# A change to a kernel

A Trainium2 kernel in Tile. Each change is traced through the code before it is run; then its result is given, and at the end why.

## The inputs

From the reference program:

~~~python
kernel_name = 'mk_recurrent_d2_jaxref_r4_2f8faf'
~~~

The reference program's inputs, by name, type and shape:

~~~text
L0_attn_x: float32 [2, 2048, 256]
L0_attn_qkv_w: float32 [256, 768]
L0_attn_qkv_b: float32 [768]
L0_attn_rq_w: float32 [256, 64]
L0_attn_rq_b: float32 [64]
L0_attn_rkv_w: float32 [256, 128]
L0_attn_rkv_b: float32 [128]
L0_attn_rout_w: float32 [64, 256]
L0_attn_rout_b: float32 [256]
L0_attn_out_w: float32 [256, 256]
L0_attn_out_b: float32 [256]
L0_attn_gl_w: float32 [16, 1]
L0_attn_gr_w: float32 [16, 1]
L0_ffn_Wr: float32 [8, 256]
L0_ffn_W1: float32 [8, 256, 1024]
L0_ffn_b1: float32 [8, 1024]
L0_ffn_Wo: float32 [1024, 256]
L0_ffn_bo: float32 [256]
L0_ffn_gamma: float32 [256]
L0_ffn_beta: float32 [256]
L1_attn_ln1_g: float32 [256]
L1_attn_ln1_b: float32 [256]
L1_attn_w_qkv: float32 [256, 768]
L1_attn_b_qkv: float32 [768]
L1_attn_w_out: float32 [256, 256]
L1_attn_b_out: float32 [256]
L1_attn_ln2_g: float32 [256]
L1_attn_ln2_b: float32 [256]
L1_attn_w1: float32 [256, 1024]
L1_attn_b1: float32 [1024]
L1_attn_w2: float32 [1024, 256]
L1_attn_b2: float32 [256]
L1_ffn_wqkv: float32 [2, 256, 1536]
L1_ffn_q_scale: float32 [2, 64]
L1_ffn_k_scale: float32 [2, 64]
L1_ffn_wo: float32 [2, 512, 256]
L1_ffn_ln_g: float32 [2, 256]
L1_ffn_ln_b: float32 [2, 256]
L1_ffn_w1: float32 [2, 256, 1364]
L1_ffn_b1: float32 [2, 1364]
L1_ffn_w2: float32 [2, 682, 256]
L1_ffn_b2: float32 [2, 256]
~~~

## The kernel

This version passes the check below. Parts that the changes do not touch are left out, as marked.

~~~python
from contextlib import ExitStack
import concourse.bass as bass
import concourse.tile as tile
from concourse import mybir
from concourse._compat import with_exitstack
F32 = mybir.dt.float32
AF = mybir.ActivationFunctionType
ALU = mybir.AluOpType
AX = mybir.AxisListType
P = 128
B, S, D = 2, 2048, 256
NT = B * S // P
TPB = S // P
GT = 4
GW = GT * P
NG = NT // GT
GPB = NG // B
E, FF = 8, 1024
I32 = mybir.dt.int32
FT = NT + E - 1
DH, INNER, HID = 64, 512, 682
HC = 6
BIG = 1e30
CAP = 1e29
# ... lines 25 to 36 stand in the diff
    cst = sb(const, [P, io["cst"].shape[1]], "cst")
    nc.sync.dma_start(cst, io["cst"])
    ident = cst[:, 0:128]
    mask_a = cst[:, 128:320], cst[:, 320:512]
    mask_c, mask_d, mask_lat = cst[:, 512:640], cst[:, 640:832], cst[:, 832:960]
    desc = cst[:, 960:968]
    before = cst[:, 968:1096]
    starts = cst[:, 1096 : 1096 + NT]
    places = cst[:, 1096 + NT : 1096 + NT + FT]
    cols = sb(const, io["cols"].shape, "cols")
    nc.sync.dma_start(cols, io["cols"])
    nhalf = sb(const, [P, 16], "nhalf")
# ... lines 49 to 55 stand in the diff
        else:
# ... lines 57 to 62 stand in the diff
        for i, pieces in enumerate(tiles):
            st = sb(pool, [P, 2, 6], "ln_st", 2)
            for j, piece in enumerate(pieces):
                nc.vector.bn_stats(st[:, j, :], piece)
            nc.vector.bn_aggr(mv[:, i, :], st[:, 0 : len(pieces), :].rearrange("p a b -> p (a b)"))
        rs = sb(pool, [P, GT], "ln_rs", 3)
        nc.gpsimd.tensor_scalar(rs[:, 0:n], mv[:, 0:n, 1], eps, 1.0, ALU.add, ALU.mult)
        nc.gpsimd.tensor_tensor(rs[:, 0:n], rs[:, 0:n], nhalf[:, 0:n], ALU.pow)
        return mv, rs
    def normalize(out, in_, mv, rs, i):
        nc.vector.tensor_scalar(out, in_, mv[:, i, 0:1], rs[:, i : i + 1], ALU.subtract, ALU.mult)
    def transposed(out, tiles, scale=None, shift=None):
        for c in range(2):
            tp = bank("tp")
            for t in range(GT):
                nc.tensor.transpose(tp[:, t * P : (t + 1) * P], tiles(t, c), ident)
            if scale is None:
                copy(c, out[:, c, :], tp)
            elif c:
# ... lines 82 to 87 stand in the diff
        def push(self, weigh, collect):
            got = weigh()
            self.flush()
            self.last = lambda: collect(got)
        def flush(self):
            if self.last is not None:
                last, self.last = self.last, None
                last()
    def soften(pr, sc, mask, mn):
        nc.vector.tensor_tensor_reduce(pr, sc, mask, 1.0, CAP, ALU.add, ALU.min, mn)
    def weigh16(pool, q, kT, bi, nk, mask, strips, zs, blk):
        banks = [bank("s") for _ in strips]
        k0 = P + 64 * (bi - nk + 1)
        for v in range(2):
            for sc, s in zip(banks, strips):
                nc.tensor.matmul(
                    sc[:, 192 * v : 192 * v + 64 * nk],
                    lhsT=q[32 * s : 32 * s + 32, v, bi, :, :].rearrange("p e q -> p (e q)"),
                    rhs=kT[32 * s : 32 * s + 32, v, k0 : k0 + 64 * nk],
# ... lines 107 to 109 left out
        prs = []
# ... lines 111 to 128 left out
    def turned(pool, prs):
        pts = []
        for pr in prs:
            nk = pr.shape[1]
            tp = bank("tp")
            for k in range(nk):
                nc.tensor.transpose(
                    tp[:, k * P : (k + 1) * P], pr[:, k, :, :].rearrange("p v j -> p (v j)"), ident
                )
            pt = sb(pool, [P, nk, P], "pt", 4)
            copies[0] += 1
            copy(copies[0], pt.rearrange("p k q -> p (k q)"), tp[:, 0 : nk * P])
            pts.append(pt)
        return pts
    def collect16(pool, prs, strips, acc, blk, nk, vs):
        pts = turned(pool, prs)
# ... lines 145 to 156 left out
    def divided(pool, acc, zs, guard):
# ... lines 158 to 163 left out
        tp = bank("tp").rearrange("p (v b n) -> p v b n", v=2, b=2)
# ... lines 165 to 197 left out
        mm = bank("s")[:, 0 : 2 * P].rearrange("p (b n) -> p b n", b=2)
# ... lines 199 to 218 left out
    def project_out(pool, o, w):
        tp = bank("tp")
        for b in range(2):
            nc.tensor.transpose(tp[:, b * P : (b + 1) * P], o[:, b, :], ident)
        oT = sb(pool, [P, 2, 2, 64], "oT")
        nc.scalar.copy(oT.rearrange("p e b q -> p b e q"), tp[:, 0 : 2 * P].rearrange("p (b e q) -> p b e q", b=2, e=2))
        mm = bank("s")[:, 0:D]
        for e in range(2):
            nc.tensor.matmul(
                mm, lhsT=oT[:, e, :, :].rearrange("p b q -> p (b q)"), rhs=w[:, e, :], start=(e == 0), stop=(e == 1)
            )
        return mm
    def load_halves(pool, name):
        n = io[name].shape[-1]
# ... lines 233 to 236 left out
    def load_rows(pool, name):
        t = sb(pool, [P, io[name].shape[-1]], name, 1)
        nc.sync.dma_start(t, io[name].to_broadcast([P, io[name].shape[-1]]))
        return t
    xin = io["L0_attn_x"].rearrange("b (n p) d -> p (b n) d", p=P)
# ... lines 242 to 247 stand in the diff
    Wo = sb(l0, [P, FF // P, D], "Wo")
    xsort = dram.tile([FT * P, D], F32, name="xsort")
    ysort = dram.tile([FT * P, D], F32, name="ysort")
    wr = sb(l0, [P, 2, E], "wr")
    nc.sync.dma_start(wr, io["WrT"].rearrange("(k p) e -> p k e", p=P))
    bo_ = load_rows(l0, "rows_b")
    bo, gamma, beta = (bo_[:, 256 * i : 256 * (i + 1)] for i in range(3))
    def prep(g):
        xg = xn[:, g * GT : (g + 1) * GT, :]
        nc.sync.dma_start(xg, xin[:, g * GT : (g + 1) * GT, :])
        mv, rs = ln_stats(l0, [[xg[:, t, :]] for t in range(GT)], 1e-5)
        for t in range(GT):
            normalize(xg[:, t, :], xg[:, t, :], mv, rs, t)
        xT = xTa[:, :, g * GW : (g + 1) * GW]
        transposed(xT, lambda t, c: xg[:, t, c * P : (c + 1) * P])
        lg = bank("s")[:, 0 : GT * E].rearrange("p (t e) -> p t e", t=GT)
# ... lines 264 to 275 left out
    def route():
# ... lines 277 to 281 left out
        total = bank("s")[:, 0 : NT * E]
        nc.tensor.matmul(total, lhsT=ones, rhs=flat, start=True, stop=True)
# ... lines 284 to 297 left out
        tiles = sb(l0, [P, E], "tiles")
# ... lines 299 to 311 left out
        at = sb(l0, [P, NT], "at")
# ... lines 313 to 327 left out
    def expert_input(i, exi):
        e = nc.sync.value_load(exi[0:1, i : i + 1], min_val=0, max_val=E - 1)
        w = sb(pm, [P, 2 * FF + FF // P], "w1", 3)
        nc.sync.dma_start(w, io["W1b"][bass.ds(e, 1), :, :].rearrange("o p n -> p (o n)"))
        xs = sb(pm, [P, D], "xs", 3)
        nc.sync.dma_start(xs, xsort[i * P : (i + 1) * P, :])
        tp = bank("tp")
# ... lines 335 to 360 left out
        mm = bank("acc")
# ... lines 362 to 366 left out
    def combine(g, ati):
# ... lines 368 to 370 left out
        for t in range(GT):
            y = sb(pm, [P, D], "yt", 4)
            nc.gpsimd.indirect_dma_start(
                y, None, ysort, bass.IndirectOffsetOnAxis(ap=ati[:, g * GT + t : g * GT + t + 1], axis=0)
# ... lines 375 to 377 left out
        mv, rs = ln_stats(l0, [[xb[:, t, :]] for t in range(GT)], 1e-12)
        for t in range(GT):
            y = xb[:, t, :]
            normalize(y, y, mv, rs, t)
            nc.vector.tensor_tensor(y, y, gamma, ALU.mult)
            nc.vector.tensor_tensor(y, y, beta, ALU.add)
        nc.scalar.activation(xb, xb, AF.Silu)
# ... lines 385 to 390 stand in the diff
    ):
        zero = sb(wa, [P, D], "zero")
        nc.vector.memset(zero, 0.0)
        prep(0)
        wqkv = sb(wa, [P, 2, 3 * D], "wqkv")
        nc.sync.dma_start(wqkv, io["L0_attn_qkv_w"].rearrange("(k p) n -> p k n", p=P))
# ... lines 397 to 410 left out
        nc.vector.tensor_scalar(brq[:, 0:1], cc("a_brq", p=64), cc("even", p=64), None, ALU.mult)
# ... lines 412 to 417 left out
        pipe = Pipe()
        kT = v_prev = pooled = rk = None
        for g in range(NG):
            gi = g % GPB
            xT = xTa[:, :, g * GW : (g + 1) * GW]
            q = sb(pa, [P, 2, 2 * GT, 2, 64], "q", 2)
            k_prev, kT = kT, sb(pa, [P, 2, P + GW], "kT")
# ... lines 425 to 466 left out
            for t in range(GT):
                n = gi * GT + t
                v_cur = project_v(pa, xT, wqkv, bv, t)
                acc = [None, None]
                def start(acc=acc):
                    if acc[0] is None:
                        acc[:] = sums()
                    return acc
                zs = sb(pa, [P, 2, 2, 4], "zs", 3)
                for blk in range(2):
                    b = 2 * n + blk
                    nk = min(3, b + 1)
                    keys = [(v_prev, 0), (v_prev, 1), (v_cur, 0), (v_cur, 1)][blk : blk + 3][3 - nk :]
                    vs = [vt[:, h, :] for vt, h in keys]
                    for strips in ((0, 1), (2, 3)):
                        pipe.push(
# ... lines 483 to 485 left out
                            lambda prs, strips=strips, blk=blk, nk=nk, vs=vs, start=start: collect16(
# ... lines 487 to 489 left out
                def weigh_latent(t=t, n=n, rq=rq, rk=rk):
# ... lines 491 to 503 left out
                    for v in range(2):
                        for blk in range(2):
                            at = 64 - 2 * (2 * n + blk)
# ... lines 507 to 575 left out
                v_prev = v_cur
        pipe.flush()
    pm = l0_ctx.enter_context(tc.tile_pool(name="pm", bufs=1, side="right"))
    ahead = expert_input(0, exi)
    last = None
    for i in range(FT):
        it = expert_first(*ahead)
        if i + 1 < FT:
            ahead = expert_input(i + 1, exi)
# ... lines 585 to 588 left out
    wd = ctx.enter_context(tc.tile_pool(name="wd", bufs=1, side="left"))
    def load_wd(l):
        wqkv = sb(wd, [P, 2, 3 * INNER], "d_wqkv")
# ... lines 592 to 594 left out
        w1 = sb(wd, [P, 2, 2, HC * P], "d_w1")
# ... lines 596 to 598 left out
        w2 = sb(wd, [P, HC, D], "d_w2")
# ... lines 600 to 606 left out
    gres = ctx.enter_context(tc.tile_pool(name="gres", bufs=1, side="right"))
    G = sb(gres, [P, NT, D], "G")
    with tc.tile_pool(name="pd", bufs=2, side="left") as pd:
        base = sb(pd, [P, TPB, 4, 32], "base", 1)
        nc.sync.dma_start(base, io["rot"].rearrange("(n p) a d -> p n a d", p=P))
        def shift(x, xs, xs_next):
            h = x[:, :, P:D]
            nc.sync.dma_start(xs[1:113, :, :], h[0:112, :, :])
            nc.sync.dma_start(xs[113:128, :, :], h[112:127, :, :])
            nc.sync.dma_start(xs[0:1, 1:GT, :], h[127:128, 0 : GT - 1, :])
            if xs_next is not None:
                nc.sync.dma_start(xs_next[0:1, 0, :], h[127:128, GT - 1, :])
        for l in range(2):
            wqkv, wo, w1, w2 = wd0 if l == 0 else load_wd(1)
            rows = sb(pd, [P, D + 128], "rows_d", 1)
            nc.sync.dma_start(rows, io["rows_d"][l : l + 1, :].to_broadcast([P, D + 128]))
            b2 = rows[:, 0:D]
            w = rows[:, D : D + 128].rearrange("p (a h d) -> p a h d", a=2, h=2)
            rw = sb(pd, [P, 4, 2, 32], "rw", 1)
# ... lines 626 to 630 left out
            def weigh64(qT, kT, blk, nk):
                banks = [bank("s") for _ in range(2)]
                k0 = P + 64 * (blk - nk + 1)
                for w in range(2):
                    for e in range(2):
                        for u in range(2):
                            nc.tensor.matmul(
                                banks[u][64 * e : 64 * e + 64, 192 * w : 192 * w + 64 * nk],
                                lhsT=qT[head64(u), 2 * w + e, 64 * blk : 64 * blk + 64],
                                rhs=kT[head64(u), 2 * w + e, k0 : k0 + 64 * nk],
                                start=True,
                                stop=True,
                            )
                prs = []
                for sc in banks:
                    pr = sb(pd, [P, nk, 2, 64], "pr", 4)
                    mn = sb(pd, [P, 2], "mn", 6)
                    for w in range(2):
                        soften(
                            pr[:, :, w, :],
                            sc[:, 192 * w : 192 * w + 64 * nk].rearrange("p (k j) -> p k j", j=64),
                            mask_d[:, 192 - 64 * nk :].rearrange("p (k j) -> p k j", j=64),
                            mn[:, w : w + 1],
                        )
                    for w in range(2):
                        p = pr[:, :, w, :]
# ... lines 657 to 664 stand in the diff
                            for e in range(2):
                                nc.tensor.matmul(
                                    acc[w][64 * e : 64 * e + 64, blk, u, :],
                                    lhsT=pts[u][64 * w : 64 * w + 64, k, 64 * e : 64 * e + 64],
                                    rhs=vs[k][64 * w : 64 * w + 64, 2 * e + u, :],
# ... lines 670 to 723 stand in the diff
                        i = 2 * u + b
# ... lines 725 to 737 stand in the diff
                        mm[:, 0:D],
                        lhsT=oT[:, c // 2, c % 2, :, :].rearrange("p b q -> p (b q)"),
                        rhs=wo[:, c, :],
# ... lines 741 to 859 stand in the diff
        nc.sync.dma_start(cw_out, io["c_out_w"].rearrange("(k p) n -> p k n", p=P))
        w1 = sb(wd, [P, 2, 4 * D], "d_w1")
        nc.sync.dma_start(w1, io["L1_attn_w1"].rearrange("(k p) n -> p k n", p=P))
        w2 = sb(wd, [P, 8, D], "d_w2")
        nc.sync.dma_start(w2, io["L1_attn_w2"].rearrange("(k p) n -> p k n", p=P))
    with tc.tile_pool(name="pc", bufs=2, side="left") as pc:
        rows = load_rows(pc, "rows_c")
        bout, b2 = rows[:, 0:256], rows[:, 256:512]
        bv = load_halves(pc, "halves_c")
        bq = masked_biases(pc, "c_bq")
# ... lines 870 to 877 stand in the diff
                normalize(h2[:, t, :], y[:, t, :], mv, rs, t)
            h2T = sb(pc, [P, 2, GW], "h2T", 1)
            transposed(h2T, lambda t, c: h2[:, t, c * P : (c + 1) * P], "c_ln2_g", "c_ln2_b")
            m1 = sb(pc, [P, 8, GW], "m1", 1)
            for c in range(8):
                mm = bank("s")
                for k in range(2):
                    nc.tensor.matmul(
                        mm, lhsT=w1[:, k, c * P : (c + 1) * P], rhs=h2T[:, k, :], start=(k == 0), stop=(k == 1)
                    )
                nc.scalar.activation(m1[:, c, :], mm, AF.Gelu, bias=cc("c_b1", c))
            out = sb(pc, [P, GT, D], "out", 1)
            for t in range(GT):
                nc.gpsimd.tensor_tensor(y[:, t, :], y[:, t, :], b2, ALU.add)
                mm = bank("s")
                for c in range(8):
                    nc.tensor.matmul(
                        mm[:, 0:D], lhsT=m1[:, c, t * P : (t + 1) * P], rhs=w2[:, c, :], start=(c == 0), stop=(c == 7)
                    )
                nc.vector.tensor_tensor(out[:, t, :], mm[:, 0:D], y[:, t, :], ALU.add)
                nc.gpsimd.tensor_tensor(out[:, t, :], out[:, t, :], G[:, g * GT + t, :], ALU.mult)
                nc.gpsimd.tensor_tensor(out[:, t, :], out[:, t, :], rg[:, t, :], ALU.add)
            nc.sync.dma_start(yout[:, g * GT : (g + 1) * GT, :], out)
        pipe = Pipe()
# ... lines 902 to 908 stand in the diff
                normalize(x[:, t, :], rg[:, t, :], mv, rs, t)
            h = sb(pc, [P, GT, D], "h", 2)
            mv, rs = ln_stats(pc, [[x[:, t, :]] for t in range(GT)], 1e-5)
            for t in range(GT):
                normalize(h[:, t, :], x[:, t, :], mv, rs, t)
            hT = sb(pc, [P, 2, GW], "hT", 1)
            transposed(hT, lambda t, c: h[:, t, c * P : (c + 1) * P], "c_ln1_g", "c_ln1_b")
            q = sb(pc, [P, 2, 2 * GT, 2, 64], "q", 2)
            k_prev, kT = kT, sb(pc, [P, 2, P + GW], "kT")
            if gi:
                nc.gpsimd.tensor_copy(kT[:, :, 64:P], k_prev[:, :, GW + 64 :])
            else:
                nc.gpsimd.memset(kT[:, :, 64:P], 0.0)
                v_prev = zero_v
            project_qk(hT, cw_qkv, q, kT, bq, "c_bk")
            y = sb(pc, [P, GT, D], "y", 2)
            for t in range(GT):
                nc.gpsimd.tensor_tensor(x[:, t, :], x[:, t, :], bout, ALU.add)
                v_cur = project_v(pc, hT, cw_qkv, bv, t)
                acc = [None, None]
                def start(acc=acc):
                    if acc[0] is None:
# ... lines 931 to 942 stand in the diff
                        def collect(prs, strips=strips, blk=blk, vs=vs, start=start, finish=finish):
                            acc = start()
                            collect16(pc, prs, strips, acc, blk, 2, vs)
                            if blk and strips[0]:
                                finish(acc)
                        pipe.push(
                            lambda q=q, kT=kT, bi=2 * t + blk, strips=strips, zs=zs, blk=blk: weigh16(
                                pc, q, kT, bi, 2, mask_c, strips, zs, blk
                            ),
                            collect,
                        )
                v_prev = v_cur
        pipe.flush()
def _constants():
# ... lines 957 to 974 left out
    base = (half + f(0.4 * DH)) / f(1.4 * DH)
    power = (t - f(S // 2)) / f(64.0)
    scale = base[None, :] ** power[:, None]
# ... lines 978 to 985 left out
def _layout(a):
# ... lines 987 to 989 left out
    w1 = a["L0_ffn_W1"].reshape(E, 2, P, FF).transpose(0, 2, 1, 3).reshape(E, P, 2 * FF)
# ... lines 991 to 993 left out
    w1 = np.zeros((2, D, 2, HC * P), np.float32)
    w1[..., :HID] = a["L1_ffn_w1"].reshape(2, D, 2, HID)
    d["d_w1"] = w1.reshape(2, D, 2 * HC * P)
    w2 = np.zeros((2, HC * P, D), np.float32)
# ... lines 998 to 1067 left out
~~~

## The check

Each version is built for the chip and then run in the instruction-level simulator with its race detector on. The run must end, and the outputs must be finite and agree with the reference within bounds. A version can fail by a data race, a semaphore race, a deadlock, NaN or inf, wrong values, a read of memory that it has not written, or a refusal by the build. The simulator fills memory that was never written with NaN and refuses most reads of bytes that still belong to an earlier tile. Tile gives a tile its slot at its first write; tiles of one tag take their slots in the order in which the code first writes them, while other ready work may be reordered; a deadlock over slots is found when the kernel is built.

## Change 1, to the kernel above

~~~diff
--- before.py
+++ after.py
@@ -25,12 +25,12 @@
 @with_exitstack
 def kernel_body(ctx: ExitStack, tc: tile.TileContext, io: dict, col: dict):
     nc = tc.nc
+    ordered = {e.engine for e in (nc.tensor, nc.vector, nc.scalar, nc.gpsimd)}
     PS = bass.MemoryType.PSUM
     def sb(pool, shape, tag, bufs=None):
         kw = {} if bufs is None else {"bufs": bufs}
         return pool.tile(list(shape), F32, name=tag, tag=tag, **kw)
     const = ctx.enter_context(tc.tile_pool(name="const", bufs=1, side="left"))
-    res = ctx.enter_context(tc.tile_pool(name="res", bufs=1, side="left"))
     ps = ctx.enter_context(tc.tile_pool(name="ps", bufs=2, space=PS))
     def bank(tag):
         return ps.tile([P, 512], F32, name=tag, tag=tag, bufs=4 if tag == "s" else 2)
@@ -49,7 +49,8 @@
     nc.vector.memset(nhalf, -0.5)
     def cc(name, i=0, p=P):
         return cols[0:p, col[name] + i : col[name] + i + 1]
-    R = sb(res, [P, NT, D], "R")
+    rmem = ctx.enter_context(tc.tile_pool(name="rmem", bufs=1, space=bass.MemoryType.DRAM))
+    rows_r = rmem.tile([B * S, D], F32, name="rows_r").rearrange("(n p) d -> p n d", p=P)
     def copy(i, out, in_):
         if i % 2:
             nc.scalar.copy(out, in_)
@@ -57,6 +58,15 @@
             nc.vector.tensor_copy(out, in_)
     def bc(ap, axis, shape):
         return ap.unsqueeze(axis).to_broadcast(list(shape))
+    def ln_moments(pool, mv, i, pieces):
+        st = sb(pool, [P, 2, 6], "ln_st", 2)
+        for j, piece in enumerate(pieces):
+            nc.vector.bn_stats(st[:, j, :], piece)
+        nc.vector.bn_aggr(mv[:, i, :], st[:, 0 : len(pieces), :].rearrange("p a b -> p (a b)"))
+    def ln_rsqrt(rs, mv, eps):
+        n = mv.shape[1]
+        nc.gpsimd.tensor_scalar(rs, mv[:, :, 1], eps, 1.0, ALU.add, ALU.mult)
+        nc.gpsimd.tensor_tensor(rs, rs, nhalf[:, 0:n], ALU.pow)
     def ln_stats(pool, tiles, eps):
         n = len(tiles)
         mv = sb(pool, [P, GT, 2], "ln_mv", 3)
@@ -82,6 +92,15 @@
                 nc.scalar.activation(out[:, c, :], tp, AF.Identity, bias=cc(shift, c), scale=cc(scale, c))
             else:
                 nc.vector.tensor_scalar(out[:, c, :], tp, cc(scale, c), cc(shift, c), ALU.mult, ALU.add)
+    def in_turn(*lanes):
+        order = []
+        for i, (a, b, lane) in enumerate(lanes):
+            total, at = sum(w for w, _ in lane), 0.0
+            for w, do in lane:
+                order.append((a + (b - a) * (at + w / 2) / total, i, len(order), do))
+                at += w
+        for _, _, _, do in sorted(order, key=lambda x: x[:3]):
+            do()
     class Pipe:
         def __init__(self):
             self.last = None
@@ -242,6 +261,7 @@
     l0_ctx = ExitStack()
     l0 = l0_ctx.enter_context(tc.tile_pool(name="l0", bufs=1, side="right"))
     dram = l0_ctx.enter_context(tc.tile_pool(name="dram", bufs=1, space=bass.MemoryType.DRAM))
+    R = sb(l0, [P, NT, D], "R")
     xn = sb(l0, [P, NT, D], "xn")
     xTa = sb(l0, [P, 2, B * S], "xTa")
     oh = sb(l0, [P, NT, E], "oh")
@@ -385,6 +405,7 @@
         rg = R[:, g * GT : (g + 1) * GT, :]
         nc.vector.tensor_tensor(rg, rg, xb, ALU.mult)
         nc.vector.tensor_tensor(rg, rg, x, ALU.add)
+        nc.sync.dma_start(rows_r[:, g * GT : (g + 1) * GT, :], rg)
     with (
         tc.tile_pool(name="wa", bufs=1, side="left") as wa,
         tc.tile_pool(name="pa", bufs=2, side="left") as pa,
@@ -657,8 +678,7 @@
                         nc.scalar.activation(p, p, AF.Exp, bias=mn[:, w : w + 1], scale=-1.0)
                     prs.append(pr)
                 return prs
-            def collect64(prs, acc, blk, vs):
-                pts = turned(pd, prs)
+            def collect64(pts, acc, blk, vs):
                 for u in range(2):
                     for k in range(len(vs)):
                         for w in range(2):
@@ -670,54 +690,167 @@
                                     start=(k == 0),
                                     stop=(k == len(vs) - 1),
                                 )
-            shifted = [None, None]
-            pipe = Pipe()
-            def feed_forward(g, x1):
-                gg = G[:, g * GT : (g + 1) * GT, :]
-                more = g % GPB < GPB - 1
-                xs = shifted[1]
-                shifted[1] = sb(pd, [P, GT, P], "xs_b") if more else None
-                shift(x1, xs, shifted[1])
-                mv, rs = ln_stats(pd, [[x1[:, t, 0:P], xs[:, t, :]] for t in range(GT)], 1e-5)
-                h2 = sb(pd, [P, GT, P], "h2", 1)
-                for t in range(GT):
-                    normalize(h2[:, t, :], x1[:, t, 0:P], mv, rs, t)
-                    normalize(xs[:, t, :], xs[:, t, :], mv, rs, t)
-                h2T = sb(pd, [P, 2, GW], "h2T", 1)
-                transposed(h2T, lambda t, c: xs[:, t, :] if c else h2[:, t, :], f"d_lg{l}", f"d_lb{l}")
-                u = sb(pd, [P, HC, GW], "u", 1)
-                for c in range(HC):
-                    ga = []
-                    for a in (1, 0):
-                        mm = bank("s")
+            shifted = {}
+            heads, x1s, tiles, scores, turns, accs, outs = {}, {}, {}, {}, {}, {}, {}
+            def shifted_rows(what, g):
+                if (what, g) not in shifted:
+                    xs = shifted[what, g] = sb(pd, [P, GT, P], what)
+                    if g % GPB == 0:
+                        nc.gpsimd.memset(xs[0:1, 0, :], 0.0)
+                return shifted[what, g]
+            def shift_group(what, g, x):
+                xs = shifted_rows(what, g)
+                shift(x, xs, shifted_rows(what, g + 1) if g % GPB < GPB - 1 else None)
+            def head(g):
+                x = G[:, g * GT : (g + 1) * GT, :]
+                lane = []
+                if l == 0:
+                    mv = sb(pd, [P, GT, 2], "h_mv", 2)
+                    rs = sb(pd, [P, GT], "h_rs", 2)
+                    lane.append((0.1, lambda: nc.sync.dma_start(x, rows_r[:, g * GT : (g + 1) * GT, :])))
+                    lane.append((2, lambda: None))
+                    for t in range(GT):
+                        lane.append((1, lambda t=t: ln_moments(pd, mv, t, [x[:, t, :]])))
+                    lane.append((1, lambda: ln_rsqrt(rs, mv, 1e-5)))
+                    lane.append((1, lambda: None))
+                    for t in range(GT):
+                        lane.append((1, lambda t=t: normalize(x[:, t, :], x[:, t, :], mv, rs, t)))
+                lane.append((0.1, lambda: shift_group("xs_a", g, x)))
+                def turn(c):
+                    if g not in heads:
+                        heads[g] = sb(pd, [P, 2, GW], "hT")
+                    tp = bank("tp")
+                    for t in range(GT):
+                        nc.tensor.transpose(
+                            tp[:, t * P : (t + 1) * P], shifted["xs_a", g][:, t, :] if c else x[:, t, 0:P], ident
+                        )
+                    copy(c, heads[g][:, c, :], tp)
+                lane.append((1, lambda: turn(0)))
+                lane.append((2, lambda: None))
+                lane.append((1, lambda: turn(1)))
+                return lane
+            def prepare(n):
+                g, t = n // GT, n % GT
+                d = {}
+                def begin():
+                    d["tab"] = tab = sb(pd, [P, 4, 2, 32], "tab")
+                    nc.gpsimd.tensor_tensor(tab, bc(base[:, n % TPB, :, :], 2, [P, 4, 2, 32]), rw, ALU.mult)
+                    d["qk"] = sb(pd, [P, 2, 8, DH], "scr", 5)
+                def project(j):
+                    mm = bank("s")
+                    for k in range(2):
+                        nc.tensor.matmul(
+                            mm,
+                            lhsT=heads[g][:, k, t * P : (t + 1) * P],
+                            rhs=wqkv[:, k, j * INNER : (j + 1) * INNER],
+                            start=(k == 0),
+                            stop=(k == 1),
+                        )
+                    copy(j + 1, d["qk"][:, j, :, :], mm.rearrange("p (h d) -> p h d", h=8))
+                def values():
+                    v = d["v"] = sb(pd, [P, 2, 4, DH + 1], "v", 4)
+                    nc.gpsimd.memset(v[:, :, :, DH : DH + 1], 1.0)
+                    mm = bank("s").rearrange("p (b n) -> p b n", b=2)
+                    for b in range(2):
                         for k in range(2):
-                            nc.tensor.matmul(
-                                mm, lhsT=w1[:, k, a, c * P : (c + 1) * P], rhs=h2T[:, k, :], start=(k == 0), stop=(k == 1)
-                            )
-                        ga.append(mm)
-                    ge = sb(pd, [P, GW], "ge")
-                    nc.scalar.activation(ge, ga[0], AF.Gelu, bias=cc(f"d_b1g{l}", c))
-                    nc.vector.scalar_tensor_tensor(u[:, c, :], ga[1], cc(f"d_b1a{l}", c), ge, ALU.add, ALU.mult)
-                for t in range(GT):
-                    nc.gpsimd.tensor_tensor(x1[:, t, :], x1[:, t, :], b2, ALU.add)
-                    mm = bank("s")
-                    for c in range(HC):
-                        nc.tensor.matmul(
-                            mm[:, 0:D], lhsT=u[:, c, t * P : (t + 1) * P], rhs=w2[:, c, :], start=(c == 0), stop=(c == HC - 1)
+                            for w in range(2):
+                                nc.tensor.matmul(
+                                    mm[64 * w : 64 * w + 64, b, :],
+                                    lhsT=heads[g][:, k, t * P + 64 * b : t * P + 64 * b + 64],
+                                    rhs=wqkv[:, k, 2 * INNER + 256 * w : 2 * INNER + 256 * w + 256],
+                                    start=(k == 0),
+                                    stop=(k == 1),
+                                )
+                    nc.scalar.copy(v[:, :, :, 0:DH], mm.rearrange("p b (h d) -> p b h d", h=4))
+                def square():
+                    d["sq"] = sb(pd, [P, 2, 8, DH], "scr", 5)
+                    nc.scalar.activation(d["sq"], d["qk"], AF.Square)
+                def cross(hf):
+                    if not hf:
+                        d["r2"] = sb(pd, [P, 2, 8, DH], "scr", 5)
+                    nc.gpsimd.tensor_tensor(
+                        d["r2"][:, :, :, 32 * hf : 32 * hf + 32],
+                        d["qk"][:, :, :, 32 - 32 * hf : 64 - 32 * hf],
+                        bc(d["tab"][:, 2:4, hf, :], 2, [P, 2, 8, 32]),
+                        ALU.mult,
+                    )
+                def lengths():
+                    inv = d["inv"] = sb(pd, [P, 2, 8], "inv")
+                    nc.vector.tensor_reduce(inv, d["sq"], AX.X, ALU.add)
+                    nc.vector.tensor_scalar(inv, inv, 1e-24, None, ALU.max)
+                    nc.gpsimd.tensor_tensor(
+                        inv.rearrange("p a h -> p (a h)"), inv.rearrange("p a h -> p (a h)"), nhalf, ALU.pow
+                    )
+                def straight():
+                    nc.vector.tensor_tensor(
+                        d["sq"],
+                        d["qk"],
+                        bc(d["tab"][:, 0:2, :, :].rearrange("p a h d -> p a (h d)"), 2, [P, 2, 8, DH]),
+                        ALU.mult,
+                    )
+                def join():
+                    nc.vector.tensor_tensor(d["sq"], d["sq"], d["r2"], ALU.add)
+                def scale():
+                    nc.vector.tensor_tensor(d["sq"], d["sq"], bc(d["inv"], 3, [P, 2, 8, DH]), ALU.mult)
+                def turn(j):
+                    if j:
+                        dst = d["kT"] = sb(pd, [P, 4, 2 * P], "kT", 3)
+                        if n % TPB:
+                            nc.gpsimd.tensor_copy(dst[:, :, 0:P], tiles[n - 1]["kT"][:, :, P:])
+                        dst = dst[:, :, P:]
+                    else:
+                        dst = d["qT"] = sb(pd, [P, 4, P], "qT", 3)
+                    tp = bank("tp")
+                    for c in range(4):
+                        nc.tensor.transpose(
+                            tp[:, c * P : (c + 1) * P],
+                            d["sq"][:, j, 2 * c : 2 * c + 2, :].rearrange("p h d -> p (h d)"),
+                            ident,
                         )
-                    nc.vector.tensor_tensor(gg[:, t, :], mm[:, 0:D], x1[:, t, :], ALU.add)
-                if l == 1:
-                    nc.scalar.activation(gg, gg, AF.Silu)
-            def attended(g, t, x, x1, acc):
+                    copy(j, dst, tp.rearrange("p (c q) -> p c q", c=4))
+                    tiles[n] = d
+                return [
+                    (0.5, begin),
+                    (2, lambda: project(0)),
+                    (2, lambda: project(1)),
+                    (1, square),
+                    (1, lambda: cross(0)),
+                    (1, lengths),
+                    (2, values),
+                    (1, lambda: cross(1)),
+                    (1, straight),
+                    (1, join),
+                    (1, scale),
+                    (1, lambda: None),
+                    (1, lambda: turn(0)),
+                    (1, lambda: turn(1)),
+                ]
+            def score(i):
+                n, blk = i // 2, i % 2
+                scores[i] = weigh64(tiles[n]["qT"], tiles[n]["kT"], blk, min(3, i % (2 * TPB) + 1))
+            def turn_weights(i):
+                turns[i] = turned(pd, scores.pop(i))
+            def sum_block(i):
+                n, blk = i // 2, i % 2
+                if not blk:
+                    accs[n] = [
+                        bank("acc")[:, 0 : 4 * (DH + 1)].rearrange("p (b u d) -> p b u d", b=2, u=2) for _ in range(2)
+                    ]
+                keys = [(m, b) for m in (n - 1, n) for b in range(2)][blk : blk + 3][3 - min(3, i % (2 * TPB) + 1) :]
+                collect64(turns.pop(i), accs[n], blk, [tiles[m]["v"][:, b, :, :] for m, b in keys])
+            def divide(n):
+                acc = accs.pop(n)
                 rz = sb(pd, [P, 2, 2, 2], "rz")
                 for w in range(2):
                     nc.vector.tensor_copy(rz[:, w, :, :], acc[w][:, :, :, DH])
                 nc.vector.reciprocal(rz, rz)
-                o = sb(pd, [P, 2, 2, 2, DH], "o", 1)
+                o = outs[n] = sb(pd, [P, 2, 2, 2, DH], "o")
                 for w in range(2):
                     nc.vector.tensor_tensor(
                         o[:, :, :, w, :], acc[w][:, :, :, 0:DH], bc(rz[:, w, :, :], 3, [P, 2, 2, DH]), ALU.mult
                     )
+            def turn_out(n):
+                o = outs[n]
                 tp = bank("tp")
                 for u in range(2):
                     for b in range(2):
@@ -725,13 +858,16 @@
                         nc.tensor.transpose(
                             tp[:, i * P : (i + 1) * P], o[:, b, u, :, :].rearrange("p w d -> p (w d)"), ident
                         )
-                oT = sb(pd, [P, 2, 2, 2, 64], "oT", 1)
+                oT = outs[n] = sb(pd, [P, 2, 2, 2, 64], "oT")
                 for u in range(2):
                     copy(
                         u,
                         oT[:, u, :, :, :].rearrange("p e b q -> p b e q"),
                         tp[:, u * 256 : (u + 1) * 256].rearrange("p (b e q) -> p b e q", b=2, e=2),
                     )
+            def project_tile(n):
+                g, t = n // GT, n % GT
+                oT = outs.pop(n)
                 mm = bank("s")
                 for c in range(4):
                     nc.tensor.matmul(
@@ -741,119 +877,106 @@
                         start=(c == 0),
                         stop=(c == 3),
                     )
-                nc.vector.tensor_tensor(x1[:, t, :], mm[:, 0:D], x[:, t, :], ALU.add)
-                if t == GT - 1:
-                    feed_forward(g, x1)
-            kT = v_cur = None
-            for g in range(NG):
-                gi = g % GPB
-                gg = G[:, g * GT : (g + 1) * GT, :]
-                x = gg
-                if l == 0:
-                    rg = R[:, g * GT : (g + 1) * GT, :]
-                    mv, rs = ln_stats(pd, [[rg[:, t, :]] for t in range(GT)], 1e-5)
+                if g not in x1s:
+                    x1s[g] = sb(pd, [P, GT, D], "x1")
+                nc.vector.tensor_tensor(x1s[g][:, t, :], mm[:, 0:D], G[:, n, :], ALU.add)
+            def finish(n):
+                return [(0.5, lambda: divide(n)), (0.5, lambda: turn_out(n)), (1, lambda: project_tile(n))]
+            def attention(g):
+                lane = []
+                for i in range(2 * GT * g, 2 * GT * (g + 1)):
+                    done = finish(i // 2 - 1) if i % 2 == 0 and i else []
+                    lane.append((1, lambda i=i: turn_weights(i)))
+                    lane += done[0:1]
+                    if i + 1 < 2 * NT:
+                        lane.append((1, lambda i=i: score(i + 1)))
+                    lane += done[1:2]
+                    lane.append((1, lambda i=i: sum_block(i)))
+                    lane += done[2:3]
+                return lane
+            def forward(g):
+                d = {}
+                def begin():
+                    d["x1"] = x1s.pop(g)
+                    shift_group("xs_b", g, d["x1"])
+                    d["mv"] = sb(pd, [P, GT, 2], "f_mv", 2)
+                    d["rs"] = sb(pd, [P, GT], "f_rs", 2)
+                    d["h2"] = sb(pd, [P, GT, P], "h2", 1)
+                    d["h2T"] = sb(pd, [P, 2, GW], "h2T", 1)
+                def moments(t):
+                    ln_moments(pd, d["mv"], t, [d["x1"][:, t, 0:P], shifted["xs_b", g][:, t, :]])
+                def norm(t):
+                    xs = shifted["xs_b", g]
+                    normalize(d["h2"][:, t, :], d["x1"][:, t, 0:P], d["mv"], d["rs"], t)
+                    normalize(xs[:, t, :], xs[:, t, :], d["mv"], d["rs"], t)
+                def turn(c):
+                    tp = bank("tp")
                     for t in range(GT):
-                        normalize(x[:, t, :], rg[:, t, :], mv, rs, t)
-                if gi == 0:
-                    pipe.flush()
-                    shifted = [sb(pd, [P, GT, P], "xs_a"), sb(pd, [P, GT, P], "xs_b")]
-                    for xs in shifted:
-                        nc.gpsimd.memset(xs[0:1, 0, :], 0.0)
-                xs = shifted[0]
-                shifted[0] = sb(pd, [P, GT, P], "xs_a") if gi < GPB - 1 else None
-                shift(x, xs, shifted[0])
-                hT = sb(pd, [P, 2, GW], "hT", 1)
-                transposed(hT, lambda t, c: xs[:, t, :] if c else x[:, t, 0:P])
-                x1 = sb(pd, [P, GT, D], "x1")
-                def prepare(t, n=gi * GT):
-                    tab = sb(pd, [P, 4, 2, 32], "tab")
-                    nc.gpsimd.tensor_tensor(tab, bc(base[:, n + t, :, :], 2, [P, 4, 2, 32]), rw, ALU.mult)
-                    qk = sb(pd, [P, 2, 8, DH], "scr", 3)
-                    v = sb(pd, [P, 2, 4, DH + 1], "v", 3)
-                    nc.gpsimd.memset(v[:, :, :, DH : DH + 1], 1.0)
-                    for j in (0, 1):
-                        mm = bank("s")
-                        for k in range(2):
-                            nc.tensor.matmul(
-                                mm,
-                                lhsT=hT[:, k, t * P : (t + 1) * P],
-                                rhs=wqkv[:, k, j * INNER : (j + 1) * INNER],
-                                start=(k == 0),
-                                stop=(k == 1),
-                            )
-                        copy(j + 1, qk[:, j, :, :], mm.rearrange("p (h d) -> p h d", h=8))
-                    mm = bank("s").rearrange("p (b n) -> p b n", b=2)
-                    for b in range(2):
-                        for k in range(2):
-                            for w in range(2):
+                        nc.tensor.transpose(
+                            tp[:, t * P : (t + 1) * P], shifted["xs_b", g][:, t, :] if c else d["h2"][:, t, :], ident
+                        )
+                    out = d["h2T"][:, c, :]
+                    if c:
+                        nc.scalar.activation(out, tp, AF.Identity, bias=cc(f"d_lb{l}", c), scale=cc(f"d_lg{l}", c))
+                    else:
+                        nc.vector.tensor_scalar(out, tp, cc(f"d_lg{l}", c), cc(f"d_lb{l}", c), ALU.mult, ALU.add)
+                def widen(cs):
+                    if "u" not in d:
+                        d["u"] = sb(pd, [P, HC, GW], "u", 1)
+                    for c in cs:
+                        ga = []
+                        for a in (1, 0):
+                            mm = bank("s")
+                            for k in range(2):
                                 nc.tensor.matmul(
-                                    mm[64 * w : 64 * w + 64, b, :],
-                                    lhsT=hT[:, k, t * P + 64 * b : t * P + 64 * b + 64],
-                                    rhs=wqkv[:, k, 2 * INNER + 256 * w : 2 * INNER + 256 * w + 256],
+                                    mm,
+                                    lhsT=w1[:, k, a, c * P : (c + 1) * P],
+                                    rhs=d["h2T"][:, k, :],
                                     start=(k == 0),
                                     stop=(k == 1),
                                 )
-                    nc.scalar.copy(v[:, :, :, 0:DH], mm.rearrange("p b (h d) -> p b h d", h=4))
-                    sq = sb(pd, [P, 2, 8, DH], "scr", 3)
-                    nc.scalar.activation(sq, qk, AF.Square)
-                    inv = sb(pd, [P, 2, 8], "inv")
-                    nc.vector.tensor_reduce(inv, sq, AX.X, ALU.add)
-                    nc.vector.tensor_scalar(inv, inv, 1e-24, None, ALU.max)
-                    nc.gpsimd.tensor_tensor(
-                        inv.rearrange("p a h -> p (a h)"), inv.rearrange("p a h -> p (a h)"), nhalf, ALU.pow
-                    )
-                    nc.vector.tensor_tensor(qk, qk, bc(inv, 3, [P, 2, 8, DH]), ALU.mult)
-                    r2 = sb(pd, [P, 2, 8, DH], "scr", 3)
-                    for hf in range(2):
-                        nc.gpsimd.tensor_tensor(
-                            r2[:, :, :, 32 * hf : 32 * hf + 32],
-                            qk[:, :, :, 32 - 32 * hf : 64 - 32 * hf],
-                            bc(tab[:, 2:4, hf, :], 2, [P, 2, 8, 32]),
-                            ALU.mult,
+                            ga.append(mm)
+                        ge = sb(pd, [P, GW], "ge")
+                        nc.scalar.activation(ge, ga[0], AF.Gelu, bias=cc(f"d_b1g{l}", c))
+                        nc.vector.scalar_tensor_tensor(d["u"][:, c, :], ga[1], cc(f"d_b1a{l}", c), ge, ALU.add, ALU.mult)
+                def narrow(t):
+                    nc.gpsimd.tensor_tensor(d["x1"][:, t, :], d["x1"][:, t, :], b2, ALU.add)
+                    mm = bank("s")
+                    for c in range(HC):
+                        nc.tensor.matmul(
+                            mm[:, 0:D],
+                            lhsT=d["u"][:, c, t * P : (t + 1) * P],
+                            rhs=w2[:, c, :],
+                            start=(c == 0),
+                            stop=(c == HC - 1),
                         )
-                    nc.vector.tensor_tensor(
-                        qk, qk, bc(tab[:, 0:2, :, :].rearrange("p a h d -> p a (h d)"), 2, [P, 2, 8, DH]), ALU.mult
-                    )
-                    nc.vector.tensor_tensor(qk, qk, r2, ALU.add)
-                    return qk, v
-                ahead = prepare(0)
-                for t in range(GT):
-                    n = gi * GT + t
-                    v_prev = v_cur
-                    qk, v_cur = ahead
-                    qT = sb(pd, [P, 4, P], "qT")
-                    k_prev, kT = kT, sb(pd, [P, 4, 2 * P], "kT", 2)
-                    if n:
-                        nc.gpsimd.tensor_copy(kT[:, :, 0:P], k_prev[:, :, P:])
-                    for j, dst in ((0, qT), (1, kT[:, :, P:])):
-                        tp = bank("tp")
-                        for c in range(4):
-                            nc.tensor.transpose(
-                                tp[:, c * P : (c + 1) * P],
-                                qk[:, j, 2 * c : 2 * c + 2, :].rearrange("p h d -> p (h d)"),
-                                ident,
-                            )
-                        copy(j, dst, tp.rearrange("p (c q) -> p c q", c=4))
-                    if t + 1 < GT:
-                        ahead = prepare(t + 1)
-                    acc = []
-                    def start(acc=acc):
-                        if not acc:
-                            acc += [
-                                bank("acc")[:, 0 : 4 * (DH + 1)].rearrange("p (b u d) -> p b u d", b=2, u=2)
-                                for _ in range(2)
-                            ]
-                        return acc
-                    for blk in range(2):
-                        nk = min(3, 2 * n + blk + 1)
-                        keys = [(v_prev, 0), (v_prev, 1), (v_cur, 0), (v_cur, 1)][blk : blk + 3][3 - nk :]
-                        def collect(prs, g=g, t=t, x=x, x1=x1, blk=blk, keys=keys, start=start):
-                            acc = start()
-                            collect64(prs, acc, blk, [vt[:, b, :, :] for vt, b in keys])
-                            if blk:
-                                attended(g, t, x, x1, acc)
-                        pipe.push(lambda qT=qT, kT=kT, blk=blk, nk=nk: weigh64(qT, kT, blk, nk), collect)
-            pipe.flush()
+                    nc.vector.tensor_tensor(G[:, g * GT + t, :], mm[:, 0:D], d["x1"][:, t, :], ALU.add)
+                lane = [(0.1, begin), (3, lambda: None)]
+                lane += [(0.7, lambda t=t: moments(t)) for t in range(GT)]
+                lane += [(1, lambda: ln_rsqrt(d["rs"], d["mv"], 1e-5)), (0.5, lambda: None)]
+                lane += [(0.7, lambda t=t: norm(t)) for t in range(GT)]
+                lane += [(0.7, lambda c=c: turn(c)) for c in range(2)] + [(0.5, lambda: None)]
+                lane += [(5, lambda: widen(range(0, 3))), (5, lambda: widen(range(3, 6)))]
+                lane += [(2.5, lambda t=t: narrow(t)) for t in range(GT)]
+                if l == 1:
+                    gg = G[:, g * GT : (g + 1) * GT, :]
+                    lane.append((0.5, lambda: nc.scalar.activation(gg, gg, AF.Silu)))
+                return lane
+            with tc.manual_schedule(engines=ordered):
+                in_turn((0, 1, head(0)))
+                in_turn((0, 1, prepare(0)), (0.4, 1, prepare(1)))
+                score(0)
+                for g in range(NG):
+                    lanes = [(0, 1, attention(g))]
+                    ahead = [unit for n in range(GT * g + 2, min(GT * g + GT + 2, NT)) for unit in prepare(n)]
+                    lanes.append((0, 1 if g < NG - 1 else 0.5, ahead))
+                    if g < NG - 1:
+                        lanes.append((0, 0.45, head(g + 1)))
+                    if g:
+                        lanes.append((0.14, 1, forward(g - 1)))
+                    in_turn(*lanes)
+                in_turn((0, 1, finish(NT - 1)))
+                in_turn((0, 1, forward(NG - 1)))
         cw_qkv = sb(wd, [P, 2, 3 * D], "d_wqkv")
         nc.sync.dma_start(cw_qkv, io["L1_attn_w_qkv"].rearrange("(k p) n -> p k n", p=P))
         cw_out = sb(wd, [P, 2, D], "d_wo")
@@ -870,8 +993,7 @@
         zero_v = sb(pc, [P, 2, P], "zero_v", 1)
         nc.vector.memset(zero_v, 0.0)
         yout = io["out"].rearrange("b (n p) d -> p (b n) d", p=P)
-        def feed_forward(g, y):
-            rg = R[:, g * GT : (g + 1) * GT, :]
+        def feed_forward(g, y, rg):
             mv, rs = ln_stats(pc, [[y[:, t, :]] for t in range(GT)], 1e-5)
             h2 = sb(pc, [P, GT, D], "h", 2)
             for t in range(GT):
@@ -902,7 +1024,8 @@
         kT = v_prev = None
         for g in range(NG):
             gi = g % GPB
-            rg = R[:, g * GT : (g + 1) * GT, :]
+            rg = sb(pc, [P, GT, D], "rg")
+            nc.sync.dma_start(rg, rows_r[:, g * GT : (g + 1) * GT, :])
             x = sb(pc, [P, GT, D], "xn")
             mv, rs = ln_stats(pc, [[rg[:, t, :]] for t in range(GT)], 1e-5)
             for t in range(GT):
@@ -931,12 +1054,12 @@
                         acc[:] = sums()
                     return acc
                 zs = sb(pc, [P, 2, 2, 4], "zs", 3)
-                def finish(acc, g=g, t=t, x=x, y=y, zs=zs):
+                def finish(acc, g=g, t=t, x=x, y=y, zs=zs, rg=rg):
                     o = divided(pc, acc, zs, False)
                     mm = project_out(pc, o.rearrange("p b v s d -> p b (v s d)"), cw_out)
                     nc.vector.tensor_tensor(y[:, t, :], mm, x[:, t, :], ALU.add)
                     if t == GT - 1:
-                        feed_forward(g, y)
+                        feed_forward(g, y, rg)
                 for blk in range(2):
                     vs = [vt[:, h, :] for vt, h in ((v_prev, 1), (v_cur, 0), (v_cur, 1))[blk : blk + 2]]
                     for strips in ((0, 1), (2, 3)):
~~~

### Trace

1. Diff in order.
 - Header: `ordered` names four engines; the pool `res` goes.
 - `R` moves to pool `l0`; DRAM tile `rows_r` is added.
 - `ln_moments` and `ln_rsqrt` are added, on tags `ln_st` and the given `mv`, `rs`.
 - `in_turn` sorts host-side closures by position.
 - `combine` stores `rg` to `rows_r`.
 - `collect64` now takes `pts`.
 - The layer D body becomes lanes: `head`, `prepare`, `attention`, `forward`. Tags: xs_a, xs_b, hT, tab, scr (5), v (4), qT and kT (3), o, oT, x1, h2, h2T, u.
 - Everything there sits under `manual_schedule`.
 - Layer C loads `rg` from `rows_r`, and `feed_forward` takes it.

2. Constants: NT=32, GT=4, NG=8, GPB=4, TPB=16. `pd` has bufs=2 by default.

3. Does `rows_r` have a writer before each read? `combine(g, ...)` ends with `nc.sync.dma_start(rows_r[:, g * GT : (g + 1) * GT, :], rg)`, after both vector writes of `rg`. Its view is `(n p) d -> p n d`, the same on the reading side. The calls of `combine` are in left-out lines; the earlier version needed them to fill R in just the same groups. The DRAM dependence is on a tile, so the load waits for the store. No fault shows in the printed lines.

4. Is space a concern? R's 32 KiB per partition leaves the D and C phases. Additions in `pd`: scr +8 KiB, kT +4, hT +4, and v, qT, o, oT about 2 each, small ones besides; about 24 KiB in all. Layer C gains 8 KiB for `rg`. During l0, R is only moved from left to right. Growth is covered.

5. Do xs_a and xs_b rotate soundly? `shift_group` for g also creates g+1, whose row 0 the DMA writes; g%4==0 gets a memset of row 0 instead. g+2 is created at the next group's shift, after `turn(1)` of g has read its tile. Two slots suffice.

6. scr with 5 slots at the start: `in_turn((0, 1, prepare(0)), (0.4, 1, prepare(1)))`. Lane total 16.5. First writes are qk0, sq0, r2_0, qk1, sq1, then r2_1 at 0.4+0.6·6/16.5=0.618. The last read of qk0 is `straight` of tile 0 at 11/16.5=0.667, later in trace. Is that a cycle? r2_1 is written by GpSimd; `straight` of tile 0 is on Vector. Vector's earlier work, including `lengths` of tile 1, reads sq1, which Scalar writes, and needs no later GpSimd result. So GpSimd stalls until Vector releases qk0. With order kept per engine, this progresses. It would be a deadlock only if the schedule were one global order, which the printed `engines=ordered` does not suggest.

7. kT, 3 slots: in group g the m-th prepared tile 4g+2+m writes kT near m/4+0.24, and needs tile 4g-1+m scored. For m=1 the last such score is `score(8g+1)`, at 2/32=0.06 against 0.49. v, 4 slots: tile 4g+3 needs `sum_block(8g+1)`, near 0.23, against roughly 0.38. Both are ahead. hT(g+1) is ready by 0.45, and tile 4g+4 begins at 0.5. acc: `divide(n-1)` precedes the next even `sum_block`. pr and pt are consumed before the next pair needs their slots.

8. Now the link between `attention(g)` and `forward(g-1)`. `project_tile(4g-1)` writes the fourth slice of x1 for group g-1, and it runs inside attention(g), as `finish(i // 2 - 1)` for i=8g. `forward(g-1)` starts with `d["x1"] = x1s.pop(g)` and shifts it. Nothing but the sort positions places one before the other. Is the project always first?

9. Middle trip, g=1 to 6. Attention lane total: 8 turns, 8 scores, 8 sums, and 4 finishes of 0.5+0.5+1, so 32. For i=8g the order is turn 1, divide 0.5, score 1, turn_out 0.5, sum 1, project 1. Project starts at 4, so its midpoint is 4.5/32=0.140625. Forward lane total at l=0: 0.1+3+2.8+1+0.5+2.8+1.4+0.5+10+10=32.1. `begin` is at 0.14+0.86·0.05/32.1=0.14134. Project comes first, by 0.0007.

10. Last trip, g=7. `if i + 1 < 2 * NT` is false for i=63, because 2·NT=64, so one score is missing and the total is 31. Project of tile 27 is at 4.5/31=0.14516. `forward(6)` is still placed by `lanes.append((0.14, 1, forward(g - 1)))`, so its `begin` remains at 0.14134. The order is reversed: `begin` runs before `project_tile(27)`.

11. Consequence. `x1s.pop(6)` returns a tile whose slices t=0..2 were written by tiles 24 to 26, and whose t=3 slice was not. `shift_group("xs_b", 6, x1)` at once traces `nc.sync.dma_start(xs[1:113, :, :], h[0:112, :, :])`, where `h = x[:, :, P:D]` covers all four t. Then `project_tile(27)` finds `if g not in x1s` true and allocates a second tile for group 6, writing its own t=3 there. No instruction ever writes t=3 of the popped tile. `moments(3)`, `norm(3)` and `narrow(3)` read it too.

12. Can Tile's dependency tracking rescue this? It orders a read behind writes already traced to that tile, and this slice has none. The slot was last held by group 4's x1, so these bytes still belong to an earlier tile, or are never written by the current one. Either is a refused read.

13. Does the extra x1 tile block the build first? First writes run x1(6), x1(6 again), x1(7). The second needs x1(5), whose last reader was in forward(5), during attention(6). Its only access is project 27's write, so it is released at once, and x1(7) may take that slot. No slot cycle arises from it.

14. l=1 repeats the reversal: forward total 32.6 puts `begin` near 0.1413, still below 0.1452. The l=0 case is met first.

15. Layer C: `rg` is passed into `finish` by default argument and has two slots. The last collect of group g is pushed late and runs during group g+1, and group g+2's load waits for group g's readers. That closes.

16. Forecast: the build should go through. The certain fault on any schedule is in layer l=0, group 7, where the shift DMAs of forward(6) read the unwritten t=3 slice of x1. The simulator should refuse that read. A slot deadlock from the overlapping prepares is the lesser alternative.

Verdict before the run: it reads memory that it has not written, or goes out of bounds (chance of passing: 4 in 100).

### Result

The version read memory that it had not written, or went out of bounds.

~~~text
RuntimeError: Attempt to read data for sbuf tensor x1_17808 (id: 2417) accessed memory that's potentially conflicting with
  - x1_15940 (line 32, id: 2183)
~~~

## Trying a fix

Steps 10 to 12 found this: `x1_17808` fits the tile popped for group 6 before `project_tile(27)` wrote its last slice, and `x1_15940` an earlier `x1` on the same bytes. The message names no layer. The forward lane must start later than 4.5/31.

~~~diff
--- before.py
+++ after.py
@@ -974,5 +974,5 @@
                         lanes.append((0, 0.45, head(g + 1)))
                     if g:
-                        lanes.append((0.14, 1, forward(g - 1)))
+                        lanes.append((0.16, 1, forward(g - 1)))
                     in_turn(*lanes)
                 in_turn((0, 1, finish(NT - 1)))
~~~

`begin` now sits at about 0.1613, behind `project_tile` at 0.1406 in groups 1 to 6 and at 0.1452 in group 7, in both layers. No second tile for group 6 is made. No space is added. `x1` of the next group is first written near 0.39, after the earlier forward lane has ended. Scores and the slots of `v`, `kT` and `hT` keep their margins. The remaining risk is a fault hidden in layer C or a slot order altered by the shift. Chance of passing: 88 in 100.

The patched version passed the check.

The patched version passed in the simulator and was not run on a chip. The patch cures the fault in both layers through one line. "The forward lane must start later than 4.5/31" is too strict: `begin` must sit there, and a start of 0.144 gives that. `if g not in x1s` still lets a misplaced unit make a second tile silently.

## Why change 1 failed

Tile holds a read behind the writes already traced to its tile; it does not hold the read behind a producer that is traced later. `in_turn` fixes the trace order by position, and nothing else puts `project_tile(4g-1)` ahead of the `begin` of `forward(g - 1)`. Before the change, `attended` wrote the last slice of `x1` and then called `feed_forward(g, x1)`. On a chip (not run) the code gives harm too: the projection of tile 27 is lost and stale bytes feed its feed-forward.

The trace in hindsight. The forecast was right. Steps 9 and 10 decided it, with 0.140625 and 0.14516 against 0.14134; step 11 followed the pop to the unwritten slice. Recounted totals 32, 31, 32.1, 32.6 and 16.5 agree. One sentence of step 11 is false: it says that no instruction ever writes t=3 of the popped tile, but `narrow(3)` adds `b2` to that slice in place. That write comes after the reads of `shift`, `moments(3)` and `norm(3)`, and itself reads the slice first, so the fault stands.

Step 6 rested on a guess about `manual_schedule`, and step 3 on left-out calls of `combine`. The patched version keeps the `scr` and `rows_r` lines and passed, which settles those doubts for the check only. The l=1 repeat of step 14 was not run by itself; there too 0.16 puts the project before `begin`.

To carry over. When hand-set positions order a producer and a consumer, recompute both positions for every group whose lane totals or spans differ, such as the first and the last, where a dropped unit changes the total.
